# A change to a kernel

A Trainium2 kernel in Tile for eight cores. Each change is traced through the code before it is run; then its result is given, and at the end why.

## The kernel

This version passes the check below.

~~~python
from contextlib import ExitStack
import concourse.bass as bass
import concourse.tile as tile
from concourse import dve_ops, mybir
from concourse.libnrt import PhysicalAddress, logical_to_physical_core_id
from concourse.replica_groups import get_dma_mask_from_physical
F32 = mybir.dt.float32
BF16 = mybir.dt.bfloat16
I32 = mybir.dt.int32
U32 = mybir.dt.uint32
U16 = mybir.dt.uint16
ACTF = mybir.ActivationFunctionType
ALU = mybir.AluOpType
AX = mybir.AxisListType
NB = 4
E = 7
def input_shard_spec():
    ax = ("core_a", "core_b", "hbm")
    return {"x": (ax, None, None), "ctx_512": (ax, None, None)}
KLIM = 200.0
def rsqrt(nc, pool, var, n, tag):
    v = pool.tile([128, n], F32, name=f"rs_v{tag}")
    y = pool.tile([128, n], F32, name=f"rs_y{tag}")
    t = pool.tile([128, n], F32, name=f"rs_t{tag}")
    nc.vector.tensor_scalar(out=v[:], in0=var, scalar1=1e-5, scalar2=None, op0=ALU.add)
    nc.vector.tensor_scalar(
        out=y[:].bitcast(I32), in0=v[:].bitcast(I32), scalar1=1, scalar2=None, op0=ALU.logical_shift_right
    )
    nc.vector.tensor_scalar(
        out=y[:].bitcast(I32), in0=y[:].bitcast(I32), scalar1=-1.0, scalar2=float(0x5F3759DF), op0=ALU.mult, op1=ALU.add
    )
    for _ in range(3):
        nc.vector.tensor_tensor(out=t[:], in0=y[:], in1=y[:], op=ALU.mult)
        nc.vector.scalar_tensor_tensor(out=t[:], in0=t[:], scalar=-0.5, in1=v[:], op0=ALU.mult, op1=ALU.mult)
        nc.vector.scalar_tensor_tensor(out=y[:], in0=t[:], scalar=1.5, in1=y[:], op0=ALU.add, op1=ALU.mult)
    return y
def kernel(tc: tile.TileContext, ins: dict, outs: list) -> None:
    nc = tc.nc
    x, ctx = ins["x"], ins["ctx_512"]
    out = outs[0]
    with ExitStack() as st:
        const = st.enter_context(tc.tile_pool(name="const", bufs=1))
        wpool = st.enter_context(tc.tile_pool(name="w", bufs=1))
        small = st.enter_context(tc.tile_pool(name="small", bufs=2))
        psp = st.enter_context(tc.tile_pool(name="psp", bufs=1, space=bass.MemoryType.PSUM))
        work = st.enter_context(tc.tile_pool(name="work", bufs=2))
        def pt(shape, dt, name):
            return psp.tile(shape, dt, name=name, tag="pt", bufs=2)
        def pbig(shape, name):
            return psp.tile(shape, F32, name=name, tag="big", bufs=2)
        def pacc(name):
            return psp.tile([128, 2, 512], F32, name=name, tag="acc", bufs=1)
        call = const.tile([128, NB, 128], BF16, name="call")
        nc.sync.dma_start(out=call[:], in_=ctx[:, :, :].rearrange("b t d -> t b d"))
        xs = []
        for b in range(NB):
            xt = const.tile([128, 512], BF16, name=f"x{b}")
            (nc.scalar if b % 2 == 0 else nc.sync).dma_start(out=xt[:], in_=x[b])
            xs.append(xt)
        wr = const.tile([128, 4, 8], BF16, name="wr")
        nc.gpsimd.memset(wr[:], 0.0)
        nc.scalar.dma_start(out=wr[:, :, 0:E], in_=ins["L0_ffn_Wr"][:, :].rearrange("(k p) e -> p k e", p=128))
        gts = const.tile([128, 2], BF16, name="gts")
        nc.gpsimd.dma_start(out=gts[:, 0:1], in_=ins["g_xattn"][:].partition_broadcast(128))
        nc.gpsimd.dma_start(out=gts[:, 1:2], in_=ins["g_ffn"][:].partition_broadcast(128))
        rbb = const.tile([128, 2, E], BF16, name="rbb")
        nc.gpsimd.dma_start(out=rbb[:, 0, :], in_=ins["L0_ffn_br"][:].partition_broadcast(128))
        nc.gpsimd.dma_start(out=rbb[:, 1, :], in_=ins["L0_ffn_gate_bias"][:].partition_broadcast(128))
        W = {}
        def load_w(key, ap):
            t = wpool.tile([128, 4, 512], BF16, name=f"w_{key[0]}_{key[1]}")
            nc.sync.dma_start(out=t[:], in_=ap.rearrange("(k p) n -> p k n", p=128))
            W[key] = t
        load_w(("u", 7), ins["L0_ffn_Wsu"][:, :])
        load_w(("g", 7), ins["L0_ffn_Wsg"][:, :])
        load_w(("d", 7), ins["L0_ffn_Wsd"][:, :])
        bst = const.tile([64, 128], BF16, name="bst")
        nc.gpsimd.dma_start(out=bst[0:28, :], in_=ins["L0_ffn_bup"][:, :].rearrange("e (k p) -> (e k) p", p=128))
        nc.gpsimd.dma_start(out=bst[28:32, :], in_=ins["L0_ffn_bsu"][:].rearrange("(k p) -> k p", p=128))
        nc.gpsimd.dma_start(out=bst[32:60, :], in_=ins["L0_ffn_bgate"][:, :].rearrange("e (k p) -> (e k) p", p=128))
        nc.gpsimd.dma_start(out=bst[60:64, :], in_=ins["L0_ffn_bsg"][:].rearrange("(k p) -> k p", p=128))
        bdn = const.tile([16, 512], BF16, name="bdn")
        nc.gpsimd.memset(bdn[:], 0.0)
        nc.gpsimd.dma_start(out=bdn[0:7, :], in_=ins["L0_ffn_bdown"][:, :])
        nc.gpsimd.dma_start(out=bdn[7:8, :], in_=ins["L0_ffn_bsd"][:].rearrange("(o h) -> o h", o=1))
        for e in range(E):
            load_w(("u", e), ins["L0_ffn_Wup"][e])
            load_w(("g", e), ins["L0_ffn_Wgate"][e])
            load_w(("d", e), ins["L0_ffn_Wdown"][e])
        def iota(shape, pattern, cm, name, dt=F32, base=0):
            t = const.tile(shape, dt, name=name)
            nc.gpsimd.iota(t[:], pattern=pattern, base=base, channel_multiplier=cm, allow_small_or_imprecise_dtypes=True)
            return t
        onesb = const.tile([128, 256], BF16, name="onesb")
        nc.vector.memset(onesb[:], 1.0)
        ident = const.tile([128, 128], BF16, name="ident")
        nc.gpsimd.affine_select(
            out=ident[:], in_=onesb[:, 0:128], pattern=[[-1, 128]], compare_op=ALU.is_equal, fill=0.0, base=0,
            channel_multiplier=1)
        xnp, cp, vvs = [], [], []
        for b in range(NB):
            t = const.tile([128, 8, 32], BF16, name=f"cp{b}")
            nc.gpsimd.memset(t[:], 1.0)
            nc.gpsimd.tensor_copy(t[:, :, 0:16], call[:, b, :].rearrange("p (k d) -> p k d", d=16))
            cp.append(t)
            t = const.tile([128, 8, 17], BF16, name=f"vv{b}")
            nc.gpsimd.memset(t[:], 1.0)
            nc.gpsimd.tensor_copy(t[:, :, 0:16], call[:, b, :].rearrange("p (k d) -> p k d", d=16))
            vvs.append(t)
            t = const.tile([128, 2, 4, 4, 32], BF16, name=f"xnp{b}")
            nc.vector.memset(t[:], 0.0)
            xnp.append(t)
        ksq = const.tile([128, NB * 128], F32, name="ksq")
        cflat = call[:].rearrange("p b d -> p (b d)")
        nc.gpsimd.tensor_tensor(out=ksq[:], in0=cflat, in1=cflat, op=ALU.mult)
        kn = const.tile([128, 32], F32, name="kn")
        nc.vector.tensor_reduce(out=kn[:], in_=ksq[:].rearrange("p (k d) -> p k d", d=16), axis=AX.X, op=ALU.add)
        kok = const.tile([128, 32], BF16, name="kok")
        nc.vector.tensor_scalar(out=kok[:], in0=kn[:], scalar1=KLIM, scalar2=None, op0=ALU.is_le)
        pf = pt([128, 32], F32, "pf")
        nc.tensor.matmul(pf[:], lhsT=onesb[:, 0:128], rhs=kok[:], start=True, stop=True)
        kmin = const.tile([128, 1], F32, name="kmin")
        nc.vector.tensor_reduce(out=kmin[:], in_=pf[:], axis=AX.X, op=ALU.min)
        kflag = const.tile([128, 1], I32, name="kflag")
        nc.vector.tensor_scalar(out=kflag[:], in0=kmin[:], scalar1=127.5, scalar2=None, op0=ALU.is_lt)
        ub = const.tile([128, 128], BF16, name="ub")
        nc.gpsimd.affine_select(
            out=ub[:], in_=onesb[:, 0:128], pattern=[[1, 128]], compare_op=ALU.is_gt, fill=0.0, base=0,
            channel_multiplier=-1)
        nc.vector.scalar_tensor_tensor(
            out=ub[:], in0=ident[:], scalar=-1024.0, in1=ub[:], op0=ALU.mult, op1=ALU.add)
        iota8 = iota([128, 8], [[1, 8]], 0, "iota8")
        iota256 = iota([128, 256], [[1, 256]], 0, "iota256")
        slot = iota([128, 2], [[128, 2]], 1, "slot")
        sel = const.tile([16, E, 128], BF16, name="sel")
        nc.gpsimd.memset(sel[:], 1.0)
        nc.gpsimd.affine_select(
            out=sel[:], in_=sel[:], pattern=[[-1, E], [0, 128]], compare_op=ALU.is_equal, fill=0.0, base=-8,
            channel_multiplier=1)
        rb = const.tile([128, 2, 8], F32, name="rb")
        nc.vector.memset(rb[:], -1.0e30)
        nc.vector.tensor_copy(rb[:, :, 0:E], rbb[:])
        tg = const.tile([128, 2], F32, name="tg")
        nc.scalar.activation(tg[:], gts[:], ACTF.Tanh)
        bT = const.tile([128, 64], F32, name="bT")
        pb = pt([128, 64], BF16, "pb")
        nc.tensor.transpose(pb[:], bst[:], ident[0:64, 0:64])
        nc.vector.tensor_copy(bT[:], pb[:])
        ggs = []
        for i in range(3):
            t = const.tile([128, 4, 256], BF16, name=f"gg{i}")
            nc.gpsimd.memset(t[:], 0.0)
            ggs.append(t)
        x1s = [const.tile([128, 2, 512], F32, name=f"x1_{g}") for g in range(2)]
        xns = [const.tile([128, 2, 512], BF16, name=f"xn_{g}") for g in range(2)]
        xTs = [const.tile([128, 4, 256], BF16, name=f"xT{g}") for g in range(2)]
        posm = [const.tile([128, 2, 8], F32, name=f"posm{g}") for g in range(2)]
        wpb = [const.tile([128, 2, 16], BF16, name=f"wpb{g}") for g in range(2)]
        wpT = [const.tile([16, 2, 128], BF16, name=f"wpT{g}") for g in range(2)]
        cnts = [const.tile([128, 2, 8], I32, name=f"cnt{g}") for g in range(2)]
        mv = const.tile([128, NB, 2], F32, name="mv")
        for b in range(NB):
            bs = small.tile([128, 6], F32, name="bs")
            nc.vector.bn_stats(bs[:], xs[b][:])
            nc.vector.bn_aggr(mv[:, b, :], bs[:])
        rstd = rsqrt(nc, const, mv[:, :, 1], NB, "a")
        for b in range(NB):
            for s in range(2):
                nc.vector.tensor_scalar(
                    out=xnp[b][:, s, :, :, 0:16].rearrange("p g k d -> p k g d"),
                    in0=xs[b][:, s * 256 : s * 256 + 256].rearrange("p (k g d) -> p k g d", g=4, d=16),
                    scalar1=mv[:, b, 0:1], scalar2=rstd[:, b : b + 1], op0=ALU.subtract, op1=ALU.mult,
                )
        def qk_transposes(b):
            kT = work.tile([128, 2, 128], BF16, name="kT")
            qT = work.tile([128, 2, 4, 128], BF16, name="qT")
            pk = pt([128, 2, 128], BF16, "pk")
            for s in range(2):
                nc.tensor.transpose(pk[:, s, :], cp[b][:, s * 4 : s * 4 + 4, :].rearrange("p k d -> p (k d)"), ident[:])
            nc.vector.tensor_copy(kT[:], pk[:])
            pq = pt([128, 2, 4, 128], BF16, "pq")
            for s in range(2):
                for g in range(4):
                    nc.tensor.transpose(pq[:, s, g, :], xnp[b][:, s, g].rearrange("p k d -> p (k d)"), ident[:])
            nc.vector.tensor_copy(qT[:], pq[:])
            return kT, qT
        flag = nc.values_load(kflag[0:1, 0:1], min_val=0, max_val=1)
        with tc.If(flag > 0):
            for b in range(NB):
                kT, qT = qk_transposes(b)
                for s in range(2):
                    mneg = small.tile([128, 4, 4], F32, name="mneg")
                    for j in range(4):
                        ps = pt([128, 4, 128], F32, "ps")
                        for g in range(4):
                            nc.tensor.matmul(
                                ps[:, g, :], lhsT=qT[32 * j : 32 * j + 16, s, g, :], rhs=kT[32 * j : 32 * j + 16, s, :],
                                start=True, stop=True)
                        nc.vector.tensor_reduce(out=mneg[:, :, j], in_=ps[:], axis=AX.X, op=ALU.max)
                    nc.vector.tensor_scalar(
                        out=xnp[b][:, s, :, :, 16], in0=mneg[:], scalar1=-1.0, scalar2=None, op0=ALU.mult)
        def attention(b):
            kT, qT = qk_transposes(b)
            P = work.tile([128, 8, 512], BF16, name="P")
            for s in range(2):
                for jp in range(2):
                    sc = pbig([128, 2, 512], "sc")
                    for jj in range(2):
                        j = jp * 2 + jj
                        nc.tensor.matmul(
                            sc[:, jj, :], lhsT=kT[32 * j : 32 * j + 17, s, :],
                            rhs=qT[32 * j : 32 * j + 17, s].rearrange("p g t -> p (g t)"), start=True, stop=True,
                        )
                    k0 = s * 4 + jp * 2
                    nc.scalar.activation(P[:, k0 : k0 + 2, :], sc[:], ACTF.Exp, scale=0.25)
            pa = pacc("po")
            po = pa[:, :, 0:272].rearrange("p f (h d) -> p f h d", d=17)
            for k in range(8):
                for g in range(4):
                    nc.tensor.matmul(
                        po[:, k // 4, (k % 4) * 4 + g, :], lhsT=P[:, k, g * 128 : (g + 1) * 128],
                        rhs=vvs[b][:, k, :], start=True, stop=True,
                    )
            rec = small.tile([128, 2, 16], F32, name="rec")
            nc.vector.reciprocal(rec[:], po[:, :, :, 16])
            nc.vector.tensor_scalar(out=rec[:], in0=rec[:], scalar1=tg[:, 0:1], scalar2=None, op0=ALU.mult)
            ao = work.tile([128, 512], F32, name="ao")
            nc.vector.tensor_tensor(
                out=ao[:].rearrange("p (f h d) -> p f h d", f=2, d=16),
                in0=po[:, :, :, 0:16], in1=rec[:].unsqueeze(3).to_broadcast([128, 2, 16, 16]), op=ALU.mult,
            )
            nc.gpsimd.tensor_tensor(out=x1s[b // 2][:, b % 2, :], in0=ao[:], in1=xs[b][:], op=ALU.add)
        def ln2_router(g):
            x1, xT = x1s[g], xTs[g]
            mv2 = small.tile([128, 2, 2], F32, name="mv2")
            for t in range(2):
                bs2 = small.tile([128, 6], F32, name="bs2")
                nc.vector.bn_stats(bs2[:], x1[:, t, :])
                nc.vector.bn_aggr(mv2[:, t, :], bs2[:])
            rs2 = rsqrt(nc, small, mv2[:, :, 1], 2, "b")
            pg = pt([128, 2, 8], F32, "pg")
            for t in range(2):
                xn2 = xns[g][:, t, :]
                nc.vector.tensor_scalar(
                    out=xn2, in0=x1[:, t, :], scalar1=mv2[:, t, 0:1], scalar2=rs2[:, t : t + 1],
                    op0=ALU.subtract, op1=ALU.mult,
                )
                px = pt([128, 4, 128], BF16, "px")
                for k in range(4):
                    nc.tensor.transpose(px[:, k, :], xn2[:, k * 128 : (k + 1) * 128], ident[:])
                nc.vector.tensor_copy(xT[:, :, t * 128 : (t + 1) * 128], px[:])
            for t in range(2):
                for k in range(4):
                    nc.tensor.matmul(
                        pg[:, t, :], lhsT=xT[:, k, t * 128 : (t + 1) * 128], rhs=wr[:, k, :],
                        start=(k == 0), stop=(k == 3),
                    )
            gate = small.tile([128, 2, 8], F32, name="gate")
            bg = small.tile([128, 2, 8], F32, name="bg")
            nc.vector.tensor_tensor(
                out=gate[:], in0=pg[:], in1=rb[:, 0:1, :].to_broadcast([128, 2, 8]), op=ALU.add)
            nc.vector.tensor_tensor(
                out=bg[:], in0=gate[:], in1=rb[:, 1:2, :].to_broadcast([128, 2, 8]), op=ALU.add)
            mx = small.tile([128, 2, 8], F32, name="mx")
            mi = small.tile([128, 2, 8], U32, name="mi")
            for t in range(2):
                nc.vector.max_with_indices(mx[:, t, :], mi[:, t, :], bg[:, t, :])
            mif = small.tile([128, 2, 2], F32, name="mif")
            nc.vector.tensor_copy(mif[:], mi[:, :, 0:2])
            oh = small.tile([128, 2, 2, 8], F32, name="oh")
            nc.vector.tensor_tensor(
                out=oh[:].rearrange("p t i e -> p (t i) e"), in0=iota8[:].unsqueeze(1).to_broadcast([128, 4, 8]),
                in1=mif[:].rearrange("p t i -> p (t i)").unsqueeze(2).to_broadcast([128, 4, 8]), op=ALU.is_equal,
            )
            M = small.tile([128, 2, 8], BF16, name="M")
            nc.vector.tensor_tensor(out=M[:], in0=oh[:, :, 0, :], in1=oh[:, :, 1, :], op=ALU.add)
            pp = pt([128, 3, 8], F32, "pp")
            nc.tensor.matmul(pp[:, 2, :], lhsT=onesb[:, 0:128], rhs=M[:, 0, :], start=True, stop=False)
            nc.tensor.matmul(pp[:, 2, :], lhsT=onesb[:, 0:128], rhs=M[:, 1, :], start=False, stop=True)
            nc.tensor.matmul(pp[:, 0, :], lhsT=ub[:], rhs=M[:, 0, :], start=True, stop=True)
            nc.tensor.matmul(pp[:, 1, :], lhsT=ub[:], rhs=M[:, 1, :], start=True, stop=False)
            nc.tensor.matmul(pp[:, 1, :], lhsT=onesb[:, 0:128], rhs=M[:, 0, :], start=False, stop=True)
            big = small.tile([128, 8], F32, name="bigc")
            nc.vector.tensor_scalar(out=cnts[g][:, 0, :], in0=pp[:, 2, :], scalar1=1.0, scalar2=None, op0=ALU.max)
            nc.vector.tensor_scalar(
                out=big[:], in0=pp[:, 2, :], scalar1=128.5, scalar2=511.0, op0=ALU.is_gt, op1=ALU.mult)
            nc.vector.tensor_scalar(out=cnts[g][:, 1, :], in0=big[:], scalar1=1.0, scalar2=None, op0=ALU.add)
            nc.vector.tensor_scalar(out=posm[g][:], in0=pp[:, 0:2, :], scalar1=1024.0, scalar2=None, op0=ALU.add)
            nc.vector.tensor_copy(wpb[g][:, :, 8:16], posm[g][:])
            Mh = small.tile([128, 2, 8], F32, name="Mh")
            nc.vector.tensor_scalar(out=Mh[:], in0=M[:], scalar1=0.5, scalar2=None, op0=ALU.mult)
            mg = small.tile([128, 2, 8], F32, name="mg")
            nc.vector.tensor_tensor(out=mg[:], in0=Mh[:], in1=gate[:], op=ALU.mult)
            gs = small.tile([128, 2], F32, name="gs")
            nc.vector.tensor_reduce(out=gs[:], in_=mg[:], axis=AX.X, op=ALU.add)
            z = small.tile([128, 2, 8], F32, name="z")
            nc.vector.tensor_tensor(
                out=z[:], in0=gate[:], in1=gs[:].unsqueeze(2).to_broadcast([128, 2, 8]), op=ALU.subtract)
            nc.scalar.activation(z[:], z[:], ACTF.Tanh)
            nc.vector.scalar_tensor_tensor(
                out=wpb[g][:, :, 0:8], in0=z[:], scalar=1.0, in1=Mh[:], op0=ALU.add, op1=ALU.mult)
            nc.vector.memset(wpb[g][:, :, 7:8], 1.0)
            pw = pt([16, 2, 128], BF16, "pw")
            for t in range(2):
                nc.tensor.transpose(pw[:, t, :], wpb[g][:, t, :], ident[:])
            nc.vector.tensor_copy(wpT[g][:], pw[:])
        regs = {}
        def load_regs(g):
            for e in range(E):
                c = cnts[g]
                n = nc.tensor.value_load(c[0:1, 0, e : e + 1], min_val=1, max_val=256)
                n2 = nc.tensor.value_load(c[0:1, 1, e : e + 1], min_val=1, max_val=512)
                r, r2 = nc.tensor.shape_register(g * 14 + 2 * e), nc.tensor.shape_register(g * 14 + 2 * e + 1)
                nc.tensor.move_shape([r, r2], [[(1, n)], [(1, n2)]])
                regs["pe", g, e], regs["pe2", g, e] = r, r2
                for eng, nm in ((nc.scalar, "act"), (nc.vector, "dve")):
                    n = eng.value_load(c[0:1, 0, e : e + 1], min_val=1, max_val=256)
                    r, r2 = eng.shape_register(g * 14 + 2 * e), eng.shape_register(g * 14 + 2 * e + 1)
                    if nm == "act":
                        n2 = eng.value_load(c[0:1, 1, e : e + 1], min_val=1, max_val=512)
                        eng.move_shape([r, r2], [[(1, n)], [(1, n2)]])
                        regs["act", g, e], regs["act2", g, e] = r, r2
                    else:
                        eng.move_shape([r, r2], [[(1, n)], [(1, n), (256, 4)]])
                        regs["dve1", g, e], regs["dve", g, e] = r, r2
        def dyn(ap, key, g, e):
            return ap if e == 7 else ap.shape_from_register(regs[key, g, e])
        state = {}
        def stage_d(i, g, e):
            s = state[i] = {}
            if e == 7:
                s["x"] = xTs[g]
                return
            S = work.tile([128, 2, 256], BF16, name="S", bufs=3)
            for t in range(2):
                nc.gpsimd.tensor_scalar(
                    out=S[:, t, :], in0=iota256[:], scalar1=posm[g][:, t, e : e + 1], scalar2=None, op0=ALU.is_equal)
            ps = pt([128, 512], F32, "pst")
            nc.tensor.matmul(
                ps[:, 0:256], lhsT=sel[:, e, :], rhs=wpT[g][:].rearrange("p t c -> p (t c)"), start=True, stop=True)
            for c in range(2):
                for t in range(2):
                    nc.tensor.matmul(
                        ps[:, 256 + c : 257 + c], lhsT=S[:, t, c * 128 : (c + 1) * 128], rhs=wpb[g][:, t, e : e + 1],
                        start=(t == 0), stop=(t == 1))
            ST = work.tile([128, 2, 256], BF16, name="ST", bufs=4)
            for c in range(2):
                nc.vector.tensor_scalar(
                    out=ST[:, c, :], in0=ps[:, 0:256], scalar1=slot[:, c : c + 1], scalar2=None, op0=ALU.is_equal)
            pr = small.tile([128, 2], F32, name="pr", bufs=4)
            nc.vector.tensor_copy(pr[:], ps[:, 256:258])
            px = pbig([128, 4, 256], "pxg")
            for m in range(4):
                for t in range(2):
                    nc.tensor.matmul(
                        dyn(px[:, m, :], "pe", g, e), lhsT=xns[g][:, t, m * 128 : (m + 1) * 128],
                        rhs=dyn(S[:, t, :], "pe", g, e), start=(t == 0), stop=(t == 1))
            xg = work.tile([128, 4, 256], BF16, name="xg")
            nc.vector.tensor_copy(dyn(xg[:], "dve", g, e), dyn(px[:], "dve", g, e))
            s["x"], s["ST"], s["pr"] = xg, ST, pr
        def ffn_up(i, g, e, kind, src):
            p = pbig([128, 4, 256], "p" + kind)
            for m in range(4):
                for k in range(4):
                    nc.tensor.matmul(
                        dyn(p[:, m, :], "pe", g, e), lhsT=W[kind, e][:, k, m * 128 : (m + 1) * 128],
                        rhs=dyn(src[:, k, :], "pe", g, e), start=(k == 0), stop=(k == 3))
            return p
        def stage_u(i, g, e):
            s = state[i]
            p = ffn_up(i, g, e, "u", s["x"])
            s["u"] = work.tile([128, 4, 256], BF16, name="u")
            for m in range(4):
                nc.vector.tensor_scalar(
                    out=dyn(s["u"][:, m, :], "dve1", g, e), in0=dyn(p[:, m, :], "dve1", g, e),
                    scalar1=bT[:, e * 4 + m : e * 4 + m + 1], scalar2=None, op0=ALU.add)
        def stage_g(i, g, e):
            s = state[i]
            p = ffn_up(i, g, e, "g", s["u"])
            sg = work.tile([128, 4, 256], BF16, name="sg")
            for m in range(4):
                nc.scalar.activation(
                    dyn(sg[:, m, :], "act", g, e), dyn(p[:, m, :], "act", g, e), ACTF.Silu,
                    bias=bT[:, 32 + e * 4 + m : 33 + e * 4 + m])
            s["gg"] = gg = ggs[i % 3]
            if e == 7:
                nc.vector.tensor_tensor(out=gg[:], in0=sg[:], in1=s["u"][:], op=ALU.mult)
            else:
                for m in range(4):
                    nc.vector.custom_op(
                        dve_ops.TENSOR_TENSOR_REDUCE, out=dyn(gg[:, m, :], "dve1", g, e),
                        in0=dyn(sg[:, m, :], "dve1", g, e), in1=dyn(s["u"][:, m, :], "dve1", g, e), s0=0.0, s1=1.0)
        def first(g):
            if g in accs:
                return False
            accs[g] = pacc(f"acc{g}")
            return True
        accs = {}
        def stage_dn(i, g, e):
            s = state[i]
            gg = s["gg"]
            if e == 7:
                st0 = first(g)
                for t in range(2):
                    for k in range(4):
                        nc.tensor.matmul(
                            accs[g][:, t, :], lhsT=gg[:, k, t * 128 : (t + 1) * 128], rhs=W["d", 7][:, k, :],
                            start=st0 and k == 0, stop=False)
                    nc.tensor.matmul(accs[g][:, t, :], lhsT=wpT[g][:, t, :], rhs=bdn[:], start=False, stop=False)
                return
            y = work.tile([128, 2, 512], BF16, name="y", bufs=3)
            for c in range(2):
                py = pt([128, 512], F32, "py")
                for k in range(4):
                    o, w = py[:], W["d", e][:, k, :]
                    if c:
                        o, w = o.shape_from_register(regs["pe2", g, e]), w.shape_from_register(regs["pe2", g, e])
                    nc.tensor.matmul(
                        o, lhsT=gg[:, k, c * 128 : (c + 1) * 128], rhs=w, start=(k == 0), stop=(k == 3))
                if c == 0:
                    nc.scalar.mul(y[:, 0, :], py[:], s["pr"][:, 0:1])
                else:
                    r = regs["act2", g, e]
                    nc.scalar.activation(
                        y[:, 1, :].shape_from_register(r), py[:].shape_from_register(r), ACTF.Identity, scale=s["pr"][:, 1:2])
            s["y"] = y
        def stage_c(i, g, e, last):
            s = state[i]
            if e == 7:
                return
            st0 = first(g)
            for c in range(2):
                for t in range(2):
                    o, w = accs[g][:, t, :], s["y"][:, c, :]
                    if c:
                        o, w = o.shape_from_register(regs["pe2", g, e]), w.shape_from_register(regs["pe2", g, e])
                    nc.tensor.matmul(
                        o, lhsT=s["ST"][:, c, t * 128 : (t + 1) * 128], rhs=w, start=st0 and c == 0,
                        stop=last and c == 1)
        every = nc.dram_tensor("every", [2, 7, 128, 2, 512], BF16)
        o4 = out[:, :, :].rearrange("(r g b) t h -> g r t b h", g=2, b=2)
        def finish_group(g, cc):
            res = work.tile([128, 2, 512], BF16, name="res")
            for t in range(2):
                nc.vector.scalar_tensor_tensor(
                    out=res[:, t, :], in0=accs[g][:, t, :], scalar=tg[:, 1:2], in1=x1s[g][:, t, :],
                    op0=ALU.mult, op1=ALU.add)
            ev = every[g]
            recv = cc.sems[g]
            for arm in tc.SwitchCoreId([mybir.EngineType.Pool], n=256):
                rank = arm.logical % 8
                base = arm.logical - rank
                if rank:
                    phys = logical_to_physical_core_id(base, arm.node_id_4)
                    pa = PhysicalAddress.from_phys(phys, node_id=arm.node_id_4)
                    mask = get_dma_mask_from_physical(arm.pa.phys, phys)
                    cc.remote_dma(
                        ev[rank - 1], res[:], remote_sem=recv, pid=pa.pnc, routing_id=pa.rid,
                        dma_engine_mask=mask)
                else:
                    if g == 0:
                        cc.wait_entry_barrier(synchronizes=[every[:, :, :, :, :]])
                    n = 0
                    for r in range(1, 8):
                        sp = logical_to_physical_core_id(base + r, arm.node_id_4)
                        n += bin(get_dma_mask_from_physical(sp, arm.pa.phys)).count("1")
                    nc.gpsimd.dma_start(out=o4[g, 0], in_=res[:])
                    cc.wait_inc(recv, n, acquire=[ev])
                    for r in range(1, 8):
                        nc.gpsimd.dma_start(out=o4[g, r], in_=ev[r - 1])
        attention(0)
        attention(1)
        ln2_router(0)
        load_regs(0)
        attention(2)
        attention(3)
        ln2_router(1)
        load_regs(1)
        jobs = [(0, 7)] + [(0, e) for e in range(E)] + [(1, 0), (1, 7)] + [(1, e) for e in range(1, E)]
        N = len(jobs)
        with tc.collective(replica_groups=[list(range(8))], shared_outs=[every[:, :, :, :, :]], sems=2) as cc:
            for i in range(-2, N + 2):
                if 0 <= i + 2 < N:
                    stage_d(i + 2, *jobs[i + 2])
                if 0 <= i + 1 < N:
                    stage_u(i + 1, *jobs[i + 1])
                if 0 <= i < N:
                    stage_g(i, *jobs[i])
                if 0 <= i - 1 < N:
                    stage_dn(i - 1, *jobs[i - 1])
                if 0 <= i - 2 < N:
                    j = i - 2
                    g, e = jobs[j]
                    last = j + 1 == N or jobs[j + 1][0] != g
                    stage_c(j, g, e, last)
                    if last:
                        finish_group(g, cc)
~~~

## The check

Each version is built for the chip and then run in the instruction-level simulator with its race detector on. The run must end, and the outputs must be finite and agree with the reference within bounds. A version can fail by a data race, a semaphore race, a deadlock, NaN or inf, wrong values, a read of memory that it has not written, or a refusal by the build. The simulator fills memory that was never written with NaN and refuses most reads of bytes that still belong to an earlier tile. Tile gives a tile its slot at its first write; tiles of one tag take their slots in the order in which the code first writes them, while other ready work may be reordered; a deadlock over slots is found when the kernel is built.

## Change 1, to the kernel above

~~~diff
--- before.py
+++ after.py
@@ -29,7 +29,7 @@
     nc.vector.tensor_scalar(
         out=y[:].bitcast(I32), in0=y[:].bitcast(I32), scalar1=-1.0, scalar2=float(0x5F3759DF), op0=ALU.mult, op1=ALU.add
     )
-    for _ in range(3):
+    for _ in range(2):
         nc.vector.tensor_tensor(out=t[:], in0=y[:], in1=y[:], op=ALU.mult)
         nc.vector.scalar_tensor_tensor(out=t[:], in0=t[:], scalar=-0.5, in1=v[:], op0=ALU.mult, op1=ALU.mult)
         nc.vector.scalar_tensor_tensor(out=y[:], in0=t[:], scalar=1.5, in1=y[:], op0=ALU.add, op1=ALU.mult)
@@ -57,15 +57,17 @@
             xt = const.tile([128, 512], BF16, name=f"x{b}")
             (nc.scalar if b % 2 == 0 else nc.sync).dma_start(out=xt[:], in_=x[b])
             xs.append(xt)
+        gts = const.tile([128, 2], BF16, name="gts")
+        rbb = const.tile([128, 2, E], BF16, name="rbb")
         wr = const.tile([128, 4, 8], BF16, name="wr")
+        bst = const.tile([64, 128], BF16, name="bst")
+        bdn = const.tile([16, 512], BF16, name="bdn")
         nc.gpsimd.memset(wr[:], 0.0)
+        nc.scalar.dma_start(out=gts[:, 0:1], in_=ins["g_xattn"][:].partition_broadcast(128))
+        nc.scalar.dma_start(out=gts[:, 1:2], in_=ins["g_ffn"][:].partition_broadcast(128))
         nc.scalar.dma_start(out=wr[:, :, 0:E], in_=ins["L0_ffn_Wr"][:, :].rearrange("(k p) e -> p k e", p=128))
-        gts = const.tile([128, 2], BF16, name="gts")
-        nc.gpsimd.dma_start(out=gts[:, 0:1], in_=ins["g_xattn"][:].partition_broadcast(128))
-        nc.gpsimd.dma_start(out=gts[:, 1:2], in_=ins["g_ffn"][:].partition_broadcast(128))
-        rbb = const.tile([128, 2, E], BF16, name="rbb")
-        nc.gpsimd.dma_start(out=rbb[:, 0, :], in_=ins["L0_ffn_br"][:].partition_broadcast(128))
-        nc.gpsimd.dma_start(out=rbb[:, 1, :], in_=ins["L0_ffn_gate_bias"][:].partition_broadcast(128))
+        nc.scalar.dma_start(out=rbb[:, 0, :], in_=ins["L0_ffn_br"][:].partition_broadcast(128))
+        nc.scalar.dma_start(out=rbb[:, 1, :], in_=ins["L0_ffn_gate_bias"][:].partition_broadcast(128))
         W = {}
         def load_w(key, ap):
             t = wpool.tile([128, 4, 512], BF16, name=f"w_{key[0]}_{key[1]}")
@@ -74,15 +76,6 @@
         load_w(("u", 7), ins["L0_ffn_Wsu"][:, :])
         load_w(("g", 7), ins["L0_ffn_Wsg"][:, :])
         load_w(("d", 7), ins["L0_ffn_Wsd"][:, :])
-        bst = const.tile([64, 128], BF16, name="bst")
-        nc.gpsimd.dma_start(out=bst[0:28, :], in_=ins["L0_ffn_bup"][:, :].rearrange("e (k p) -> (e k) p", p=128))
-        nc.gpsimd.dma_start(out=bst[28:32, :], in_=ins["L0_ffn_bsu"][:].rearrange("(k p) -> k p", p=128))
-        nc.gpsimd.dma_start(out=bst[32:60, :], in_=ins["L0_ffn_bgate"][:, :].rearrange("e (k p) -> (e k) p", p=128))
-        nc.gpsimd.dma_start(out=bst[60:64, :], in_=ins["L0_ffn_bsg"][:].rearrange("(k p) -> k p", p=128))
-        bdn = const.tile([16, 512], BF16, name="bdn")
-        nc.gpsimd.memset(bdn[:], 0.0)
-        nc.gpsimd.dma_start(out=bdn[0:7, :], in_=ins["L0_ffn_bdown"][:, :])
-        nc.gpsimd.dma_start(out=bdn[7:8, :], in_=ins["L0_ffn_bsd"][:].rearrange("(o h) -> o h", o=1))
         for e in range(E):
             load_w(("u", e), ins["L0_ffn_Wup"][e])
             load_w(("g", e), ins["L0_ffn_Wgate"][e])
@@ -97,22 +90,8 @@
         nc.gpsimd.affine_select(
             out=ident[:], in_=onesb[:, 0:128], pattern=[[-1, 128]], compare_op=ALU.is_equal, fill=0.0, base=0,
             channel_multiplier=1)
-        xnp, cp, vvs = [], [], []
-        for b in range(NB):
-            t = const.tile([128, 8, 32], BF16, name=f"cp{b}")
-            nc.gpsimd.memset(t[:], 1.0)
-            nc.gpsimd.tensor_copy(t[:, :, 0:16], call[:, b, :].rearrange("p (k d) -> p k d", d=16))
-            cp.append(t)
-            t = const.tile([128, 8, 17], BF16, name=f"vv{b}")
-            nc.gpsimd.memset(t[:], 1.0)
-            nc.gpsimd.tensor_copy(t[:, :, 0:16], call[:, b, :].rearrange("p (k d) -> p k d", d=16))
-            vvs.append(t)
-            t = const.tile([128, 2, 4, 4, 32], BF16, name=f"xnp{b}")
-            nc.vector.memset(t[:], 0.0)
-            xnp.append(t)
         ksq = const.tile([128, NB * 128], F32, name="ksq")
-        cflat = call[:].rearrange("p b d -> p (b d)")
-        nc.gpsimd.tensor_tensor(out=ksq[:], in0=cflat, in1=cflat, op=ALU.mult)
+        nc.scalar.activation(ksq[:], call[:].rearrange("p b d -> p (b d)"), ACTF.Square)
         kn = const.tile([128, 32], F32, name="kn")
         nc.vector.tensor_reduce(out=kn[:], in_=ksq[:].rearrange("p (k d) -> p k d", d=16), axis=AX.X, op=ALU.add)
         kok = const.tile([128, 32], BF16, name="kok")
@@ -123,55 +102,32 @@
         nc.vector.tensor_reduce(out=kmin[:], in_=pf[:], axis=AX.X, op=ALU.min)
         kflag = const.tile([128, 1], I32, name="kflag")
         nc.vector.tensor_scalar(out=kflag[:], in0=kmin[:], scalar1=127.5, scalar2=None, op0=ALU.is_lt)
-        ub = const.tile([128, 128], BF16, name="ub")
-        nc.gpsimd.affine_select(
-            out=ub[:], in_=onesb[:, 0:128], pattern=[[1, 128]], compare_op=ALU.is_gt, fill=0.0, base=0,
-            channel_multiplier=-1)
-        nc.vector.scalar_tensor_tensor(
-            out=ub[:], in0=ident[:], scalar=-1024.0, in1=ub[:], op0=ALU.mult, op1=ALU.add)
-        iota8 = iota([128, 8], [[1, 8]], 0, "iota8")
-        iota256 = iota([128, 256], [[1, 256]], 0, "iota256")
-        slot = iota([128, 2], [[128, 2]], 1, "slot")
-        sel = const.tile([16, E, 128], BF16, name="sel")
-        nc.gpsimd.memset(sel[:], 1.0)
-        nc.gpsimd.affine_select(
-            out=sel[:], in_=sel[:], pattern=[[-1, E], [0, 128]], compare_op=ALU.is_equal, fill=0.0, base=-8,
-            channel_multiplier=1)
-        rb = const.tile([128, 2, 8], F32, name="rb")
-        nc.vector.memset(rb[:], -1.0e30)
-        nc.vector.tensor_copy(rb[:, :, 0:E], rbb[:])
-        tg = const.tile([128, 2], F32, name="tg")
-        nc.scalar.activation(tg[:], gts[:], ACTF.Tanh)
-        bT = const.tile([128, 64], F32, name="bT")
-        pb = pt([128, 64], BF16, "pb")
-        nc.tensor.transpose(pb[:], bst[:], ident[0:64, 0:64])
-        nc.vector.tensor_copy(bT[:], pb[:])
-        ggs = []
-        for i in range(3):
-            t = const.tile([128, 4, 256], BF16, name=f"gg{i}")
-            nc.gpsimd.memset(t[:], 0.0)
-            ggs.append(t)
-        x1s = [const.tile([128, 2, 512], F32, name=f"x1_{g}") for g in range(2)]
-        xns = [const.tile([128, 2, 512], BF16, name=f"xn_{g}") for g in range(2)]
-        xTs = [const.tile([128, 4, 256], BF16, name=f"xT{g}") for g in range(2)]
-        posm = [const.tile([128, 2, 8], F32, name=f"posm{g}") for g in range(2)]
-        wpb = [const.tile([128, 2, 16], BF16, name=f"wpb{g}") for g in range(2)]
-        wpT = [const.tile([16, 2, 128], BF16, name=f"wpT{g}") for g in range(2)]
-        cnts = [const.tile([128, 2, 8], I32, name=f"cnt{g}") for g in range(2)]
+        xnp, cp, vvs = [], [], []
+        for b in range(NB):
+            t = const.tile([128, 8, 32], BF16, name=f"cp{b}")
+            nc.gpsimd.memset(t[:], 1.0)
+            nc.gpsimd.tensor_copy(t[:, :, 0:16], call[:, b, :].rearrange("p (k d) -> p k d", d=16))
+            cp.append(t)
+            t = const.tile([128, 2, 4, 4, 32], BF16, name=f"xnp{b}")
+            (nc.vector if b < 2 else nc.gpsimd).memset(t[:], 0.0)
+            xnp.append(t)
         mv = const.tile([128, NB, 2], F32, name="mv")
-        for b in range(NB):
-            bs = small.tile([128, 6], F32, name="bs")
-            nc.vector.bn_stats(bs[:], xs[b][:])
-            nc.vector.bn_aggr(mv[:, b, :], bs[:])
-        rstd = rsqrt(nc, const, mv[:, :, 1], NB, "a")
-        for b in range(NB):
+        rstds = []
+        for h in range(2):
+            for b in (2 * h, 2 * h + 1):
+                bs = small.tile([128, 6], F32, name="bs")
+                nc.vector.bn_stats(bs[:], xs[b][:])
+                nc.vector.bn_aggr(mv[:, b, :], bs[:])
+            rstds.append(rsqrt(nc, const, mv[:, 2 * h : 2 * h + 2, 1], 2, f"a{h}"))
+        def ln1(b, dst):
             for s in range(2):
                 nc.vector.tensor_scalar(
-                    out=xnp[b][:, s, :, :, 0:16].rearrange("p g k d -> p k g d"),
+                    out=dst[:, s, :, :, 0:16].rearrange("p g k d -> p k g d"),
                     in0=xs[b][:, s * 256 : s * 256 + 256].rearrange("p (k g d) -> p k g d", g=4, d=16),
-                    scalar1=mv[:, b, 0:1], scalar2=rstd[:, b : b + 1], op0=ALU.subtract, op1=ALU.mult,
+                    scalar1=mv[:, b, 0:1], scalar2=rstds[b // 2][:, b % 2 : b % 2 + 1],
+                    op0=ALU.subtract, op1=ALU.mult,
                 )
-        def qk_transposes(b):
+        def qk_transposes(b, xq):
             kT = work.tile([128, 2, 128], BF16, name="kT")
             qT = work.tile([128, 2, 4, 128], BF16, name="qT")
             pk = pt([128, 2, 128], BF16, "pk")
@@ -181,13 +137,18 @@
             pq = pt([128, 2, 4, 128], BF16, "pq")
             for s in range(2):
                 for g in range(4):
-                    nc.tensor.transpose(pq[:, s, g, :], xnp[b][:, s, g].rearrange("p k d -> p (k d)"), ident[:])
+                    nc.tensor.transpose(pq[:, s, g, :], xq[:, s, g].rearrange("p k d -> p (k d)"), ident[:])
             nc.vector.tensor_copy(qT[:], pq[:])
             return kT, qT
-        flag = nc.values_load(kflag[0:1, 0:1], min_val=0, max_val=1)
+        flag = nc.values_load(
+            kflag[0:1, 0:1], engines=[mybir.EngineType.PE, mybir.EngineType.DVE], min_val=0, max_val=1,
+            skip_runtime_bounds_check_because="a comparison writes 0 or 1")
         with tc.If(flag > 0):
+            xq = work.tile([128, 2, 4, 4, 32], BF16, name="xq", bufs=1)
+            nc.vector.memset(xq[:], 0.0)
             for b in range(NB):
-                kT, qT = qk_transposes(b)
+                ln1(b, xq)
+                kT, qT = qk_transposes(b, xq)
                 for s in range(2):
                     mneg = small.tile([128, 4, 4], F32, name="mneg")
                     for j in range(4):
@@ -199,8 +160,55 @@
                         nc.vector.tensor_reduce(out=mneg[:, :, j], in_=ps[:], axis=AX.X, op=ALU.max)
                     nc.vector.tensor_scalar(
                         out=xnp[b][:, s, :, :, 16], in0=mneg[:], scalar1=-1.0, scalar2=None, op0=ALU.mult)
+        for b in range(NB):
+            t = const.tile([128, 8, 17], BF16, name=f"vv{b}")
+            nc.gpsimd.memset(t[:], 1.0)
+            nc.gpsimd.tensor_copy(t[:, :, 0:16], call[:, b, :].rearrange("p (k d) -> p k d", d=16))
+            vvs.append(t)
+        tg = const.tile([128, 2], F32, name="tg")
+        nc.scalar.activation(tg[:], gts[:], ACTF.Tanh)
+        nc.scalar.dma_start(out=bst[0:28, :], in_=ins["L0_ffn_bup"][:, :].rearrange("e (k p) -> (e k) p", p=128))
+        nc.scalar.dma_start(out=bst[28:32, :], in_=ins["L0_ffn_bsu"][:].rearrange("(k p) -> k p", p=128))
+        nc.scalar.dma_start(out=bst[32:60, :], in_=ins["L0_ffn_bgate"][:, :].rearrange("e (k p) -> (e k) p", p=128))
+        nc.scalar.dma_start(out=bst[60:64, :], in_=ins["L0_ffn_bsg"][:].rearrange("(k p) -> k p", p=128))
+        nc.gpsimd.memset(bdn[:], 0.0)
+        nc.scalar.dma_start(out=bdn[0:7, :], in_=ins["L0_ffn_bdown"][:, :])
+        nc.scalar.dma_start(out=bdn[7:8, :], in_=ins["L0_ffn_bsd"][:].rearrange("(o h) -> o h", o=1))
+        ub = const.tile([128, 128], BF16, name="ub")
+        bT = const.tile([128, 64], F32, name="bT")
+        rb = const.tile([128, 2, 8], F32, name="rb")
+        iota8 = iota([128, 8], [[1, 8]], 0, "iota8")
+        iota256 = iota([128, 256], [[1, 256]], 0, "iota256")
+        slot = iota([128, 2], [[128, 2]], 1, "slot")
+        sel = const.tile([16, E, 128], BF16, name="sel")
+        ggs = [const.tile([128, 4, 256], BF16, name=f"gg{i}") for i in range(3)]
+        def moe_constants():
+            nc.gpsimd.affine_select(
+                out=ub[:], in_=onesb[:, 0:128], pattern=[[1, 128]], compare_op=ALU.is_gt, fill=0.0, base=0,
+                channel_multiplier=-1)
+            nc.vector.scalar_tensor_tensor(
+                out=ub[:], in0=ident[:], scalar=-1024.0, in1=ub[:], op0=ALU.mult, op1=ALU.add)
+            nc.vector.memset(rb[:], -1.0e30)
+            nc.vector.tensor_copy(rb[:, :, 0:E], rbb[:])
+            pb = pt([128, 64], BF16, "pb")
+            nc.tensor.transpose(pb[:], bst[:], ident[0:64, 0:64])
+            nc.vector.tensor_copy(bT[:], pb[:])
+            nc.gpsimd.memset(sel[:], 1.0)
+            nc.gpsimd.affine_select(
+                out=sel[:], in_=sel[:], pattern=[[-1, E], [0, 128]], compare_op=ALU.is_equal, fill=0.0, base=-8,
+                channel_multiplier=1)
+            for t in ggs:
+                nc.gpsimd.memset(t[:], 0.0)
+        x1s = [const.tile([128, 2, 512], F32, name=f"x1_{g}") for g in range(2)]
+        xns = [const.tile([128, 2, 512], BF16, name=f"xn_{g}") for g in range(2)]
+        xTs = [const.tile([128, 4, 256], BF16, name=f"xT{g}") for g in range(2)]
+        posm = [const.tile([128, 2, 8], F32, name=f"posm{g}") for g in range(2)]
+        wpb = [const.tile([128, 2, 16], BF16, name=f"wpb{g}") for g in range(2)]
+        wpT = [const.tile([16, 2, 128], BF16, name=f"wpT{g}") for g in range(2)]
+        cnts = [const.tile([128, 8, 2], I32, name=f"cnt{g}") for g in range(2)]
         def attention(b):
-            kT, qT = qk_transposes(b)
+            ln1(b, xnp[b])
+            kT, qT = qk_transposes(b, xnp[b])
             P = work.tile([128, 8, 512], BF16, name="P")
             for s in range(2):
                 for jp in range(2):
@@ -281,10 +289,10 @@
             nc.tensor.matmul(pp[:, 1, :], lhsT=ub[:], rhs=M[:, 1, :], start=True, stop=False)
             nc.tensor.matmul(pp[:, 1, :], lhsT=onesb[:, 0:128], rhs=M[:, 0, :], start=False, stop=True)
             big = small.tile([128, 8], F32, name="bigc")
-            nc.vector.tensor_scalar(out=cnts[g][:, 0, :], in0=pp[:, 2, :], scalar1=1.0, scalar2=None, op0=ALU.max)
+            nc.vector.tensor_scalar(out=cnts[g][:, :, 0], in0=pp[:, 2, :], scalar1=1.0, scalar2=None, op0=ALU.max)
             nc.vector.tensor_scalar(
                 out=big[:], in0=pp[:, 2, :], scalar1=128.5, scalar2=511.0, op0=ALU.is_gt, op1=ALU.mult)
-            nc.vector.tensor_scalar(out=cnts[g][:, 1, :], in0=big[:], scalar1=1.0, scalar2=None, op0=ALU.add)
+            nc.vector.tensor_scalar(out=cnts[g][:, :, 1], in0=big[:], scalar1=1.0, scalar2=None, op0=ALU.add)
             nc.vector.tensor_scalar(out=posm[g][:], in0=pp[:, 0:2, :], scalar1=1024.0, scalar2=None, op0=ALU.add)
             nc.vector.tensor_copy(wpb[g][:, :, 8:16], posm[g][:])
             Mh = small.tile([128, 2, 8], F32, name="Mh")
@@ -305,24 +313,15 @@
                 nc.tensor.transpose(pw[:, t, :], wpb[g][:, t, :], ident[:])
             nc.vector.tensor_copy(wpT[g][:], pw[:])
         regs = {}
-        def load_regs(g):
-            for e in range(E):
-                c = cnts[g]
-                n = nc.tensor.value_load(c[0:1, 0, e : e + 1], min_val=1, max_val=256)
-                n2 = nc.tensor.value_load(c[0:1, 1, e : e + 1], min_val=1, max_val=512)
-                r, r2 = nc.tensor.shape_register(g * 14 + 2 * e), nc.tensor.shape_register(g * 14 + 2 * e + 1)
-                nc.tensor.move_shape([r, r2], [[(1, n)], [(1, n2)]])
-                regs["pe", g, e], regs["pe2", g, e] = r, r2
-                for eng, nm in ((nc.scalar, "act"), (nc.vector, "dve")):
-                    n = eng.value_load(c[0:1, 0, e : e + 1], min_val=1, max_val=256)
-                    r, r2 = eng.shape_register(g * 14 + 2 * e), eng.shape_register(g * 14 + 2 * e + 1)
-                    if nm == "act":
-                        n2 = eng.value_load(c[0:1, 1, e : e + 1], min_val=1, max_val=512)
-                        eng.move_shape([r, r2], [[(1, n)], [(1, n2)]])
-                        regs["act", g, e], regs["act2", g, e] = r, r2
-                    else:
-                        eng.move_shape([r, r2], [[(1, n)], [(1, n), (256, 4)]])
-                        regs["dve1", g, e], regs["dve", g, e] = r, r2
+        def load_regs(i, g, e):
+            why = "a count of 256 tokens, at least 1, and one of two constants"
+            for eng, nm in ((nc.tensor, "pe"), (nc.scalar, "act"), (nc.vector, "dve")):
+                _, (n, n2) = nc.values_load_multi_w_load_instructions(
+                    cnts[g][0:1, e, :], engines=[eng.engine], min_val=1, max_val=512,
+                    skip_runtime_bounds_check_because=why)
+                r = [eng.shape_register((i % 8) * 4 + k) for k in range(3)]
+                eng.move_shape(r, [[(1, n)], [(1, n2)], [(1, n), (256, 4)]])
+                regs[nm, g, e], regs[nm + "2", g, e], regs[nm + "4", g, e] = r
         def dyn(ap, key, g, e):
             return ap if e == 7 else ap.shape_from_register(regs[key, g, e])
         state = {}
@@ -331,6 +330,7 @@
             if e == 7:
                 s["x"] = xTs[g]
                 return
+            load_regs(i, g, e)
             S = work.tile([128, 2, 256], BF16, name="S", bufs=3)
             for t in range(2):
                 nc.gpsimd.tensor_scalar(
@@ -343,11 +343,11 @@
                     nc.tensor.matmul(
                         ps[:, 256 + c : 257 + c], lhsT=S[:, t, c * 128 : (c + 1) * 128], rhs=wpb[g][:, t, e : e + 1],
                         start=(t == 0), stop=(t == 1))
-            ST = work.tile([128, 2, 256], BF16, name="ST", bufs=4)
+            ST = work.tile([128, 2, 256], BF16, name="ST", bufs=6)
             for c in range(2):
                 nc.vector.tensor_scalar(
                     out=ST[:, c, :], in0=ps[:, 0:256], scalar1=slot[:, c : c + 1], scalar2=None, op0=ALU.is_equal)
-            pr = small.tile([128, 2], F32, name="pr", bufs=4)
+            pr = small.tile([128, 2], F32, name="pr", bufs=6)
             nc.vector.tensor_copy(pr[:], ps[:, 256:258])
             px = pbig([128, 4, 256], "pxg")
             for m in range(4):
@@ -355,8 +355,8 @@
                     nc.tensor.matmul(
                         dyn(px[:, m, :], "pe", g, e), lhsT=xns[g][:, t, m * 128 : (m + 1) * 128],
                         rhs=dyn(S[:, t, :], "pe", g, e), start=(t == 0), stop=(t == 1))
-            xg = work.tile([128, 4, 256], BF16, name="xg")
-            nc.vector.tensor_copy(dyn(xg[:], "dve", g, e), dyn(px[:], "dve", g, e))
+            xg = work.tile([128, 4, 256], BF16, name="xg", bufs=3)
+            nc.vector.tensor_copy(dyn(xg[:], "dve4", g, e), dyn(px[:], "dve4", g, e))
             s["x"], s["ST"], s["pr"] = xg, ST, pr
         def ffn_up(i, g, e, kind, src):
             p = pbig([128, 4, 256], "p" + kind)
@@ -369,10 +369,10 @@
         def stage_u(i, g, e):
             s = state[i]
             p = ffn_up(i, g, e, "u", s["x"])
-            s["u"] = work.tile([128, 4, 256], BF16, name="u")
+            s["u"] = work.tile([128, 4, 256], BF16, name="u", bufs=3)
             for m in range(4):
                 nc.vector.tensor_scalar(
-                    out=dyn(s["u"][:, m, :], "dve1", g, e), in0=dyn(p[:, m, :], "dve1", g, e),
+                    out=dyn(s["u"][:, m, :], "dve", g, e), in0=dyn(p[:, m, :], "dve", g, e),
                     scalar1=bT[:, e * 4 + m : e * 4 + m + 1], scalar2=None, op0=ALU.add)
         def stage_g(i, g, e):
             s = state[i]
@@ -388,8 +388,8 @@
             else:
                 for m in range(4):
                     nc.vector.custom_op(
-                        dve_ops.TENSOR_TENSOR_REDUCE, out=dyn(gg[:, m, :], "dve1", g, e),
-                        in0=dyn(sg[:, m, :], "dve1", g, e), in1=dyn(s["u"][:, m, :], "dve1", g, e), s0=0.0, s1=1.0)
+                        dve_ops.TENSOR_TENSOR_REDUCE, out=dyn(gg[:, m, :], "dve", g, e),
+                        in0=dyn(sg[:, m, :], "dve", g, e), in1=dyn(s["u"][:, m, :], "dve", g, e), s0=0.0, s1=1.0)
         def first(g):
             if g in accs:
                 return False
@@ -470,15 +470,17 @@
                         nc.gpsimd.dma_start(out=o4[g, r], in_=ev[r - 1])
         attention(0)
         attention(1)
+        moe_constants()
         ln2_router(0)
-        load_regs(0)
         attention(2)
         attention(3)
         ln2_router(1)
-        load_regs(1)
         jobs = [(0, 7)] + [(0, e) for e in range(E)] + [(1, 0), (1, 7)] + [(1, e) for e in range(1, E)]
         N = len(jobs)
-        with tc.collective(replica_groups=[list(range(8))], shared_outs=[every[:, :, :, :, :]], sems=2) as cc:
+        ET = mybir.EngineType
+        with tc.collective(
+            replica_groups=[list(range(8))], shared_outs=[every[:, :, :, :, :]], sems=2
+        ) as cc, tc.manual_schedule(engines={ET.PE, ET.Activation, ET.DVE}):
             for i in range(-2, N + 2):
                 if 0 <= i + 2 < N:
                     stage_d(i + 2, *jobs[i + 2])
~~~

### Trace

1. Hunks in order.
 - `rsqrt`: three Newton trips become two.
 - Small loads (`gts`, `rbb`, `bst`, `bdn`) move from the gpsimd queue to the scalar queue.
 - `ksq` moves from a Pool multiply to `ACTF.Square`.
 - `xnp`, `cp` and `vvs` are built later, and two `xnp` memsets go to Pool.
 - LN1 splits into `rstds` and `ln1(b, dst)`. The guarded branch gets its own `xq`, and `flag` is loaded on PE and DVE only.
 - Constants move into `moe_constants()`.
 - `cnts` becomes `[128, 8, 2]`, and `load_regs` runs per job with shape registers `(i % 8) * 4 + k`.
 - Depths: `ST` 4 to 6, `pr` 4 to 6, `xg` 2 to 3, `u` 2 to 3.
 - `tc.manual_schedule` is added for PE, Activation and DVE.

2. Are two Newton trips enough? The shift-and-subtract seed is off by at most about 3.4e-2. One trip leaves about 1.5 × e² = 1.8e-3, the second about 5e-6. The results are rounded to BF16 in `xnp` and `xns` (about 4e-3), so 5e-6 disappears below that.

3. Scalar-queue loads: HWDGE may not cast, as the Trainium skill states on DMA. Are the sources BF16? `wr`, `x` and all of `W` are BF16 tiles already loaded from scalar or sync without a cast. The dtypes of `g_xattn` and the biases are not printed. Their BF16 landing tiles, widened afterwards into F32 `tg`, `rb` and `bT`, suggest BF16 sources. A small doubt stays. For `bdn`, the memset stands before both DMAs in the code and overlaps them, so the tracked write-after-write dependency orders them.

4. `ksq`: ScalarE reads BF16 `call` in SBUF and writes F32 in SBUF, `[128, 512]` on both sides. Square is a listed function. The values match the multiply closely enough for a threshold of 200.

5. Guarded branch: could `xnp` be read before it is filled? `xq` is memset, then `ln1(b, xq)` fills columns 0:16. Only rows `32*j : 32*j+16` are used in the score matmuls. The branch writes `xnp[b][..., 16]`, while `attention` calls `ln1(b, xnp[b])`, touching 0:16 only, so the shift survives. The four `xnp` memsets precede the branch. Columns 17:31 are zero in both tiles, so the transposes read written bytes. If the branch is skipped, column 16 is zero, as before.

6. Flag on two engines: the branch body holds `ln1` (vector), transposes and matmuls (tensor), copies, reductions and a memset (vector). Nothing there names scalar, gpsimd or a DMA, so PE and DVE are exactly the engines that need it.

7. Names after the move: `vvs` is appended before `attention(0)`. `ub`, `rb`, `bT`, `sel` and `ggs` are written by `moe_constants()` before `ln2_router(0)`. `iota8`, `iota256` and `slot` are filled at creation. `tg` is written before `attention` reads `tg[:, 0:1]`. `rstds[b // 2]` has width 2 and matches `mv[:, 2h:2h+2, 1]`.

8. Counts: the writes `cnts[g][:, :, 0]` and `[:, :, 1]` cover 8 entries each. The load `cnts[g][0:1, e, :]` gives (n, n2) for that e. n is 1..256 and n2 is 1 or 512, all inside 1..512. The declared bound 512 on n exceeds the 256-column slices, but real counts come from 256 tokens. Whether the builder uses the declared bound on a shape register is not shown.

9. Shape registers: the top index is 7*4+2 = 30, against 27 before. Is a register rewritten while still needed? Trip i loads job i+2, and the oldest job still using its registers is i-2 in `stage_c`, a span of five. Reuse comes eight jobs later: job 1 (0,0) uses 4..6 and job 9 is (1,7), which skips loading. Job 2 uses 8..10 and job 10 rewrites them at trip 8, while job 2's last use is trip 4. The engines are held in code order. Keys read are `pe`, `pe2`, `act`, `act2`, `dve`, `dve4`; all are written by `regs[nm...]` for every e below 7.

10. Fixed order on three engines: can a slot wait form a cycle? `ST` is written for job i+2 before `stage_c` reads job i-2, so five must live; `bufs=6` holds them (four would not). `pr` lives from i+2 to i-1, four of 6. `xg` and `u` need two of 3, `y` two of 3, and gg two of 3. The `big` tag runs px(i+2), pu(i+1), pg(i), each drained by an earlier instruction before its slot returns. `pt` alternates `pst`, py c=0 and py c=1, each read right after.

11. The single `acc`: `acc0` is last read by `finish_group(0)` at trip 9, job 7. `acc1` is first written by `stage_dn` of job 9 at trip 10. The read precedes it in code, so no cycle forms. `stage_c` of job 8 comes later in trip 10, with start False. Pool only supplies `S`, `x1s` and the sends, and on rank 0 its wait depends on peers that do not wait for rank 0's compute.

12. PSUM: `pt` 2 banks, `big` 2 × 2, `acc` 2, eight in all, unchanged.

13. SBUF grew by about 8 KiB, so bytes per partition are summed with 32-byte padding.
 - Weights: 24 × 4096 = 98304.
 - Const: up to `kflag` 9600; `cp` 2048; `xnp` 8192; `mv` 32; rsqrt 192; `vv` 1152; `tg` to `slot` 1696; `sel` 1792; gg 6144; `x1` 8192; `xn` and `xT` 8192; the rest 1408. Sum 48640.
 - Work: `kT` 1024, `qT` 4096, `xq` 2048, `P` 16384, `ao` 4096, `S` 3072, `ST` 6144, `xg` 6144, `u` 6144, `sg` 4096, `y` 6144, `res` 4096. Sum 63488.
 - Small: 2368.
 The total is 212800. The Trainium skill's SBUF page gives about 208 KiB usable, which is 212992. It fits, with few bytes to spare. A hidden allocation could refuse the build, but no printed line makes one.

14. Weighing: no certain fault was found. The narrowest place is the SBUF total, closed by 212800 under about 208 KiB. The riskiest new access is the register-shaped one under a fixed order, closed by `(i % 8) * 4 + k` and `bufs=6`. A pass is expected, and a build refusal is the likeliest alternative.

Verdict before the run: it passes the check (chance of passing: 72 in 100).

### Result

The version passed the check.

## Why change 1 passed

A near version deadlocked:

~~~text
concourse.bass_interp.DeadlockException: Deadlock detected!
Tile ST_1545 (needed by I-1546, InstTensorScalarPtr from kernel.py::348) is waiting for a slot of tag 'ST' (without tag= or offset=, a tile's tag is its name) of pool 'work' (bufs=4); all of that tag's slots are held by ST_1114, ST_1197, ST_1303, ST_1423.
Tile S_2105 (needed by I-2106, InstTensorScalarPtr from kernel.py::336) is waiting for a slot of tag 'S' (without tag= or offset=, a tile's tag is its name) of pool 'work' (bufs=3); all of that tag's slots are held by S_1662, S_1788, S_1914.
[cut]
~~~

From that version to this one:

~~~diff
--- before.py
+++ after.py
@@ -344,9 +344,9 @@
                         ps[:, 256 + c : 257 + c], lhsT=S[:, t, c * 128 : (c + 1) * 128], rhs=wpb[g][:, t, e : e + 1],
                         start=(t == 0), stop=(t == 1))
-            ST = work.tile([128, 2, 256], BF16, name="ST", bufs=4)
+            ST = work.tile([128, 2, 256], BF16, name="ST", bufs=6)
             for c in range(2):
                 nc.vector.tensor_scalar(
                     out=ST[:, c, :], in0=ps[:, 0:256], scalar1=slot[:, c : c + 1], scalar2=None, op0=ALU.is_equal)
-            pr = small.tile([128, 2], F32, name="pr", bufs=4)
+            pr = small.tile([128, 2], F32, name="pr", bufs=6)
             nc.vector.tensor_copy(pr[:], ps[:, 256:258])
             px = pbig([128, 4, 256], "pxg")
@@ -356,5 +356,5 @@
                         dyn(px[:, m, :], "pe", g, e), lhsT=xns[g][:, t, m * 128 : (m + 1) * 128],
                         rhs=dyn(S[:, t, :], "pe", g, e), start=(t == 0), stop=(t == 1))
-            xg = work.tile([128, 4, 256], BF16, name="xg")
+            xg = work.tile([128, 4, 256], BF16, name="xg", bufs=3)
             nc.vector.tensor_copy(dyn(xg[:], "dve4", g, e), dyn(px[:], "dve4", g, e))
             s["x"], s["ST"], s["pr"] = xg, ST, pr
@@ -370,5 +370,5 @@
             s = state[i]
             p = ffn_up(i, g, e, "u", s["x"])
-            s["u"] = work.tile([128, 4, 256], BF16, name="u")
+            s["u"] = work.tile([128, 4, 256], BF16, name="u", bufs=3)
             for m in range(4):
                 nc.vector.tensor_scalar(
~~~

The easiest place to break is the `ST` tag once `tc.manual_schedule` fixes the order on PE, Activation and DVE. `stage_d(i + 2, ...)` writes `ST`, and `stage_c` reads job i-2 last in the same trip. At that write five tiles are live. `bufs=6` covers five.

The near version had `bufs=4`. Its message names `ST_1545` waiting while four earlier `ST` tiles hold every slot. These are likely jobs 1 to 5, in trip 3. The `ST` write on DVE waits for `stage_c` of job 1. Ahead of that on PE stands `stage_g` of job 3. Its `big` tile needs the slot of job 5's `px`, whose DVE copy stands behind the blocked write. The `S` wait is likely a consequence: Pool runs ahead until PE stops releasing `S`.

The deciding rule, from the code, is that a tile held across trips in a fixed order needs as many slots as are live when the next is written, if the read that frees a slot waits for work behind that write. When the next is written, `pr` has four live, `xg` two and `u` two, so their extra slots prevent nothing here. The original kernel also had `bufs=4`. There no manual order was set, so ready PE work such as `stage_c` of job 1 could move ahead of `stage_g` of job 3 and free the slot.

On a chip. No chip run of this version is shown, and a pass in the simulator leaves that open.

The trace in hindsight. Step 10 decided it: "five must live; `bufs=6` holds them (four would not)" is what the near version's deadlock shows. Recounted, `pr` is four, `xg`, `u`, `y` and gg two each, PSUM eight banks, and SBUF 212800 bytes; all stand. Step 11 is false in "Pool only supplies `S`, `x1s` and the sends": Pool also writes `cp`, `vvs`, `ub`, `sel`, the gg zeros and the iotas, and on rank 0 the output copies. Its acc order still holds. Step 3 inferred BF16 sources that are not printed, and step 13 left a hidden allocation open. The pass settles both for the build and the simulator.

To carry over. When a change fixes the instruction order on several engines, count for each tag the tiles live at its first write, from the writing stage to the last reading stage, and compare with `bufs`; a depth that sufficed under free reordering can deadlock.
